# A change to a kernel

A Trainium2 kernel in Tile for eight cores. Each change is traced through the code before it is run; then its result is given, and at the end why.

## The inputs

From the reference program:

~~~python
kernel_name = 'mk_seq_preln_d1_jaxref_r4_f7f46e'
_drawn_inputs = setup_float32
def setup_float32(seed: int=0):
    np.random.seed(seed)
    _w = jnp.asarray
    def _L0_attn_setup():
        import jax, jax.numpy as jnp
        import numpy as np
        B, S, D, N = (16, 512, 256, 16)
        key = jax.random.key(0)
        ks = jax.random.split(key, 8)
        sc = lambda d: 1.0 / np.sqrt(d)
        return {'x': jax.random.normal(ks[0], (B, S, D), jnp.float32), 'WA': jax.random.normal(ks[1], (N, D), jnp.float32) * sc(D), 'WB': jax.random.normal(ks[2], (N, D), jnp.float32) * sc(D), 'WC': jax.random.normal(ks[3], (D, N), jnp.float32) * sc(N), 'WD': jax.random.normal(ks[4], (D, D), jnp.float32) * sc(D), 'bD': jax.random.normal(ks[5], (D,), jnp.float32) * 0.01, 'Wg': jax.random.normal(ks[6], (D, D), jnp.float32) * sc(D), 'bg': jax.random.normal(ks[7], (D,), jnp.float32) * 0.01}
    _L0_attn_in = _L0_attn_setup()
    def _L0_ffn_setup():
        import jax, jax.numpy as jnp
        import numpy as np
        B, S, H = (2, 512, 256)
        E, K, F_EXP, F_SHARED = (16, 2, 128, 256)
        key = jax.random.key(0)
        ks = jax.random.split(key, 9)
        sc = 1.0 / np.sqrt(H)
        scf = 1.0 / np.sqrt(F_EXP)
        scfs = 1.0 / np.sqrt(F_SHARED)
        return {'x': jax.random.normal(ks[0], (B, S, H), dtype=jnp.float32), 'router_w': jax.random.normal(ks[1], (H, E), dtype=jnp.float32) * sc, 'gate_w': jax.random.normal(ks[2], (E, H, F_EXP), dtype=jnp.float32) * sc, 'up_w': jax.random.normal(ks[3], (E, H, F_EXP), dtype=jnp.float32) * sc, 'down_w': jax.random.normal(ks[4], (E, F_EXP, H), dtype=jnp.float32) * scf, 'shared_gate_w': jax.random.normal(ks[5], (H, F_SHARED), dtype=jnp.float32) * sc, 'shared_up_w': jax.random.normal(ks[6], (H, F_SHARED), dtype=jnp.float32) * sc, 'shared_down_w': jax.random.normal(ks[7], (F_SHARED, H), dtype=jnp.float32) * scfs}
    _L0_ffn_in = _L0_ffn_setup()
    _d = {'L0_attn_x': _L0_attn_in['x'], 'L0_attn_WA': _L0_attn_in['WA'], 'L0_attn_WB': _L0_attn_in['WB'], 'L0_attn_WC': _L0_attn_in['WC'], 'L0_attn_WD': _L0_attn_in['WD'], 'L0_attn_bD': _L0_attn_in['bD'], 'L0_attn_Wg': _L0_attn_in['Wg'], 'L0_attn_bg': _L0_attn_in['bg'], 'L0_ffn_router_w': _L0_ffn_in['router_w'], 'L0_ffn_gate_w': _L0_ffn_in['gate_w'], 'L0_ffn_up_w': _L0_ffn_in['up_w'], 'L0_ffn_down_w': _L0_ffn_in['down_w'], 'L0_ffn_shared_gate_w': _L0_ffn_in['shared_gate_w'], 'L0_ffn_shared_up_w': _L0_ffn_in['shared_up_w'], 'L0_ffn_shared_down_w': _L0_ffn_in['shared_down_w']}
    _x0 = _d['L0_attn_x']
    _d['L0_attn_x'] = jax.random.normal(jax.random.fold_in(jax.random.key(0), 1), (16, 512, 256), dtype=_x0.dtype)
    del _x0
    return _d
def setup_float32(seed=0):
    import zlib
    import numpy as np
    out = dict(_drawn_inputs(seed))
    spreads = {}
    factors = {'L0_attn_bD': 7.758, 'L0_attn_bg': 8.0}
    for name, (base, spread) in spreads.items():
        noise = np.random.default_rng([zlib.crc32(name.encode()), seed]).standard_normal(out[name].shape)
        drawn = base * np.exp(spread * noise) if base else spread * noise
        out[name] = jnp.asarray(drawn.astype(out[name].dtype))
    for name, factor in factors.items():
        out[name] = (out[name] * factor).astype(out[name].dtype)
    return out
def setup_inputs():
    return {k: jnp.asarray(v).astype(jnp.bfloat16) for k, v in setup_float32(0).items()}
~~~

## The kernel

This version passes the check below.

~~~python
import concourse.bass as bass
from concourse import mybir
from concourse.libnrt import PhysicalAddress
from concourse.replica_groups import logical_to_physical_core_id, get_dma_mask_from_physical
from concourse.masks import make_identity
BF = mybir.dt.bfloat16
F32 = mybir.dt.float32
I32 = mybir.dt.int32
U32 = mybir.dt.uint32
AF = mybir.ActivationFunctionType
OP = mybir.AluOpType
AX = mybir.AxisListType
ET = mybir.EngineType
E = 16
P = 128
TS = 112
NO = 1024 // (TS + 1)
NT = E + NO
NS = NT * TS
BIG = 8388608.0
def input_shard_spec():
    return {"L0_attn_x": (("core_a", "core_b", "hbm"), None, None)}
def kernel(tc, ins, outs):
    nc = tc.nc
    out = outs[0]
    with (
        tc.sbuf_pool(name="const", bufs=1) as cp,
        tc.sbuf_pool(name="work", bufs=3) as wp,
        tc.sbuf_pool(name="half", bufs=2) as hp,
        tc.sbuf_pool(name="small", bufs=8) as sp,
        tc.sbuf_pool(name="xg", bufs=5) as xp,
    ):
        rx = cp.tile([P, 8, 2, 4, 256], BF, name="rx")
        osb = [cp.tile([P, 4, 256], BF, name=f"osb{h}") for h in range(2)]
        with tc.collective(replica_groups=[list(range(8))], shared_outs=[rx[:]], sems=6) as cc:
            sems = iter(cc.sems)
            def send(pieces):
                sent = [(next(sems), h, slice(j0, j0 + nj)) for h, j0, nj in pieces]
                for arm in tc.SwitchCoreId([ET.Pool], n=128):
                    rank = arm.logical % 8
                    if rank == 0:
                        if sent[0][0] is cc.sems[0]:
                            cc.wait_entry_barrier(synchronizes=[rx[:]])
                    else:
                        dst = PhysicalAddress.from_phys(
                            logical_to_physical_core_id(arm.logical - rank, arm.node_id_4), node_id=arm.node_id_4)
                        mask = get_dma_mask_from_physical(arm.pa.phys, dst.phys)
                        for sem, h, js in sent:
                            cc.remote_dma(rx[:, rank, h, js, :], osb[h][:, js, :], remote_sem=sem,
                                          pid=dst.pnc, routing_id=dst.rid, dma_engine_mask=mask)
                return sent
            def store(sent):
                ov = out[:, :, :].rearrange("(r h) (p j) d -> h r p j d", h=2, p=P)
                for sem, h, js in sent:
                    nc.scalar.dma_start(out=ov[h, 0][:, js, :], in_=osb[h][:, js, :])
                for arm in tc.SwitchCoreId([ET.Pool, ET.SP], n=128):
                    if arm.logical % 8 == 0:
                        inc = 0
                        for r in range(1, 8):
                            src = logical_to_physical_core_id(arm.logical + r, arm.node_id_4)
                            inc += bin(get_dma_mask_from_physical(src, arm.pa.phys)).count("1")
                        for sem, h, js in sent:
                            cc.wait_inc(sem, inc, acquire=[rx[:, :, h, js, :]])
                            nc.sync.dma_start(out=ov[h, 1:8][:, :, js, :].rearrange("r p j d -> p r j d"), in_=rx[:, 1:8, h, js, :])
            with (
                tc.psum_pool(name="psT", bufs=2) as pst,
                tc.psum_pool(name="psM", bufs=4) as psm,
                tc.psum_pool(name="psV", bufs=2) as psv,
            ):
                K(tc, nc, ins, cp, wp, hp, sp, xp, pst, psm, psv, osb, send, store).run()
class K:
    def __init__(self, tc, nc, ins, cp, wp, hp, sp, xp, pst, psm, psv, osb, send, store):
        self.__dict__.update(locals())
    def t(self, shape, dt=BF):
        return self.pst.tile(shape, dt, name="t")
    def m(self, shape, dt=F32):
        return self.psm.tile(shape, dt, name="m")
    def v(self, shape, dt=F32):
        return self.psv.tile(shape, dt, name="v")
    def run(self):
        self.setup()
        self.ln1(0)
        self.zx(0, (0, 1))
        self.scan(0)
        self.ln1(1)
        self.zx(0, (2, 3))
        self.scan(1)
        self.gate(0)
        self.rank(0)
        self.zx(1, range(4))
        self.gate(1)
        self.rank(1)
        self.route(1)
        self.dispatch(1, self.ix)
        self.sel = [slice(e, e + 1) for e in range(E)]
        self.experts([(0, t) for t in range(0, E, 4)])
        self.shared_gu(0)
        self.route(0)
        self.slots(0)
        self.gather(0)
        self.weights(0)
        self.shared_d(0)
        self.slots(1)
        self.weights(1)
        self.experts([(1, t) for t in range(0, E, 4)])
        self.combine(0, (3,))
        self.overflow()
        self.gather(1, (0,))
        s0 = self.send([(0, 0, 2), (0, 2, 2)])
        self.gather(1, (1, 2, 3))
        self.shared_gu(1)
        self.shared_d(1)
        for j in range(4):
            self.combine(1, (j,))
        s2 = self.send([(1, j, 1) for j in range(4)])
        self.store(s0 + s2)
    def setup(self):
        nc, cp, ins = self.nc, self.cp, self.ins
        V = nc.vector
        ident = self.ident = cp.tile([P, P], BF, name="ident")
        make_identity(nc, ident[:])
        mhalf = self.mhalf = cp.tile([P, 4], F32, name="mhalf")
        V.memset(mhalf[:], -0.5)
        warm = cp.tile([P, 512], BF, name="warm")
        V.memset(warm[:], 0.0)
        pwm = self.m([P, 512])
        for i in range(9):
            nc.tensor.matmul(pwm[:], warm[:, 0:128], warm[:], start=True, stop=True)
        wab = cp.tile([48, 256], BF, name="wab")
        V.memset(wab[:], 0.0)
        wb = self.wb = cp.tile([P, 512], BF, name="wb")
        V.memset(wb[:], 0.0)
        wcT = self.wcT = cp.tile([P, 256], BF, name="wcT")
        V.memset(wcT[:], 0.0)
        self.hsx = []
        for b in range(2):
            h = cp.tile([P, 512], BF, name=f"hsx{b}")
            V.memset(h[:], 0.0)
            V.memset(h[0:1, :], 1.0)
            self.hsx.append(h)
        zt = cp.tile([P, 1, 256], BF, name="zt")
        V.memset(zt[:], 0.0)
        dum = cp.tile([1, 1], F32, name="dum")
        nc.scalar.activation(out=dum[:], in_=mhalf[0:1, 0:1], func=AF.Silu)
        ones = self.ones = cp.tile([P, P], BF, name="ones")
        V.memset(ones[:], 1.0)
        tri = self.tri = cp.tile([P, P], BF, name="tri")
        nc.gpsimd.affine_select(out=tri[:], in_=ones[:], pattern=[[1, P]], compare_op=OP.is_gt, fill=0.0,
                                base=0, channel_multiplier=-1)
        ioi = cp.tile([P, 16], I32, name="ioi")
        nc.gpsimd.iota(ioi[:], pattern=[[1, 16]], base=0, channel_multiplier=0)
        iop = cp.tile([P, 1], I32, name="iop")
        nc.gpsimd.iota(iop[:], pattern=[[1, 1]], base=0, channel_multiplier=1)
        self.ioe = cp.tile([P, 16], F32, name="ioe")
        self.late = [V.tensor_copy(out=self.ioe[:], in_=ioi[:])]
        self.iopf = cp.tile([P, 1], F32, name="iopf")
        self.late.append(V.tensor_copy(out=self.iopf[:], in_=iop[:]))
        self.one17 = cp.tile([P, 17], F32, name="one17")
        V.memset(self.one17[:], 1.0)
        self.dse = cp.tile([P, 16], F32, name="dse")
        V.tensor_scalar(out=self.dse[:], in0=self.ioe[:], scalar1=-float(TS), scalar2=float((E - 1) * TS), op0=OP.mult, op1=OP.add)
        self.off = cp.tile([P, 16], BF, name="off")
        V.memset(self.off[:], -(TS + 1) / 2.0 / P)
        io4i = cp.tile([P, 4 * TS], I32, name="io4i")
        nc.gpsimd.iota(io4i[:], pattern=[[1, TS], [0, 4]], base=1, channel_multiplier=0)
        self.io4 = cp.tile([P, 1, TS, 4], BF, name="io4")
        self.late.append(V.tensor_copy(out=self.io4[:, 0].rearrange("p s e -> p (s e)"), in_=io4i[:]))
        self.tq = []
        for b in range(2):
            tq = cp.tile([P, 17], F32, name=f"tq{b}")
            V.memset(tq[:, 0:1], 0.0)
            self.tq.append(tq)
        x = ins["L0_attn_x"]
        xt = self.xt = [cp.tile([P, 4, 256], BF, name=f"xt{b}") for b in range(2)]
        wgd = cp.tile([P, 4, 256], BF, name="wgd")
        wc = cp.tile([P, 2, 16], BF, name="wc")
        rw = self.rw = cp.tile([P, 2, 16], BF, name="rw")
        gw = self.gw = cp.tile([P, 2, E, 128], BF, name="gw")
        uw = self.uw = cp.tile([P, 2, E, 128], BF, name="uw")
        dw = self.dw = cp.tile([P, E, 256], BF, name="dw")
        sgw = self.sgw = cp.tile([P, 2, 2, 128], BF, name="sgw")
        suw = self.suw = cp.tile([P, 2, 2, 128], BF, name="suw")
        sdw = self.sdw = cp.tile([P, 2, 256], BF, name="sdw")
        S, A = nc.sync.dma_start, nc.scalar.dma_start
        for q in range(2):
            S(out=xt[0][:, 2 * q:2 * q + 2, :], in_=x[0].rearrange("(p j) d -> p j d", p=P)[:, 2 * q:2 * q + 2, :])
        S(out=xt[1][:], in_=x[1].rearrange("(p j) d -> p j d", p=P))
        A(out=wab[0:16, :], in_=ins["L0_attn_WA"][:, :])
        A(out=wab[32:48, :], in_=ins["L0_attn_WB"][:, :])
        A(out=wgd[:, 0:2, :], in_=ins["L0_attn_Wg"].rearrange("(c p) d -> p c d", p=P))
        S(out=wgd[:, 2:4, :], in_=ins["L0_attn_WD"].rearrange("(c p) d -> p c d", p=P))
        S(out=wc[:], in_=ins["L0_attn_WC"].rearrange("(c p) n -> p c n", p=P))
        S(out=wb[0:1, 0:256], in_=ins["L0_attn_bg"].rearrange("(a d) -> a d", a=1))
        S(out=wb[0:1, 256:512], in_=ins["L0_attn_bD"].rearrange("(a d) -> a d", a=1))
        S(out=rw[:], in_=ins["L0_ffn_router_w"].rearrange("(c p) e -> p c e", p=P))
        self.xs, self.ys = [], []
        for b in range(2):
            xs = nc.dram_tensor(f"xs{b}", [NS, 256], BF)
            self.xs.append(xs)
            self.ys.append(nc.dram_tensor(f"ys{b}", [NS, 256], BF))
        S(out=sgw[:], in_=ins["L0_ffn_shared_gate_w"].rearrange("(c p) (e f) -> p c e f", p=P, f=128))
        S(out=suw[:], in_=ins["L0_ffn_shared_up_w"].rearrange("(c p) (e f) -> p c e f", p=P, f=128))
        S(out=sdw[:], in_=ins["L0_ffn_shared_down_w"].rearrange("(e p) h -> p e h", p=P))
        for b in range(2):
            S(out=self.ys[b][E * TS:NS, :].rearrange("(p a) d -> p a d", p=TS), in_=zt[0:TS].broadcast_to([TS, NO, 256]))
            n0 = 0 if b else E
            S(out=self.xs[b][n0 * TS:NS, :].rearrange("(p a) d -> p a d", p=TS), in_=zt[0:TS].broadcast_to([TS, NT - n0, 256]))
        for c in range(2):
            S(out=gw[:, c], in_=ins["L0_ffn_gate_w"].rearrange("e (c p) f -> c p e f", p=P)[c])
            S(out=uw[:, c], in_=ins["L0_ffn_up_w"].rearrange("e (c p) f -> c p e f", p=P)[c])
        S(out=dw[:], in_=ins["L0_ffn_down_w"].rearrange("e p h -> p e h"))
        wabT = self.wabT = cp.tile([P, 2, 48], BF, name="wabT")
        wgdT = self.wgdT = cp.tile([P, 2, 512], BF, name="wgdT")
        pa = self.m([P, 2, 48], BF)
        for k in range(2):
            nc.tensor.transpose(pa[:, k, :], wab[:, k * 128:(k + 1) * 128], ident[0:48, 0:48])
        self.late2 = [V.tensor_copy(out=wabT[:], in_=pa[:])]
        for k in range(2):
            pw = self.m([P, 512], BF)
            for q in range(4):
                nc.tensor.transpose(pw[:, q * 128:(q + 1) * 128], wgd[:, q, k * 128:(k + 1) * 128], ident[:])
            if k == 0:
                nc.scalar.copy(out=wgdT[:, k, :], in_=pw[:])
            else:
                self.late2.append(V.tensor_copy(out=wgdT[:, k, :], in_=pw[:]))
        pc = self.m([16, 256], BF)
        for q in range(2):
            nc.tensor.transpose(pc[:, q * 128:(q + 1) * 128], wc[:, q, :], ident[:])
        nc.scalar.copy(out=wcT[32:48, :], in_=pc[:])
        nc.scalar.mul(out=wb[32:48, 256:512], in_=pc[:], mul=-1.0)
        pr = self.m([P, 16])
        for k in range(2):
            nc.tensor.matmul(pr[:], self.ones[:], rw[:, k, :], start=(k == 0), stop=(k == 1))
        self.rwm = cp.tile([P, 16], BF, name="rwm")
        nc.scalar.mul(out=self.rwm[:], in_=pr[:], mul=-1.0 / 256)
        self.x1 = [cp.tile([P, 4, 256], F32, name=f"x1_{b}") for b in range(2)]
        self.xn2 = [cp.tile([P, 4, 256], BF, name=f"xn2_{b}") for b in range(2)]
        self.x2T = [cp.tile([P, 2, 512], BF, name=f"x2T{b}") for b in range(2)]
        self.idx, self.c12, self.emap, self.inc, self.lg, self.m8, self.xT, self.fin, self.novt = ([None] * 2 for _ in range(9))
        self.sh = [[cp.tile([P, 512], BF, name=f"sh{b}{e}") for e in range(2)] for b in range(2)]
        self.mx = [cp.tile([P, 2, 4], F32, name=f"mx{b}") for b in range(2)]
        self.rs2 = [cp.tile([P, 4, 1], F32, name=f"rs2_{b}") for b in range(2)]
        self.x1T = [cp.tile([P, 2, 512], BF, name=f"x1T{b}") for b in range(2)]
        self.xg, self.st, self.ps = {}, {}, {}
        self.zps, self.last_ab, self.pows = [[], []], None, []
        self.scans, self.tms, self.xns, self.xna, self.x2l, self.ranks = [], [], [], [], [], [None, None]
        self.yg2 = cp.tile([P, 8, 256], BF, name="yg2")
        self.yg = [cp.tile([P, 8, 256], BF, name=f"yg{b}") for b in range(2)]
    def stats(self, src, js):
        nc, sp = self.nc, self.sp
        n = len(js)
        st = sp.tile([P, n, 6], F32, name="st")
        mv = sp.tile([P, n, 2], F32, name="mv")
        rs = sp.tile([P, n], F32, name="rs")
        ve = sp.tile([P, n], F32, name="ve")
        for i, j in enumerate(js):
            nc.vector.bn_stats(out=st[:, i, :], in_=src[:, j, :])
            nc.vector.bn_aggr(out=mv[:, i, :], in_=st[:, i, :])
        self.ve = nc.vector.tensor_scalar(out=ve[:], in0=mv[:, :, 1], scalar1=1e-5, scalar2=None, op0=OP.add)
        i = nc.gpsimd.tensor_tensor(out=rs[:], in0=ve[:], in1=self.mhalf[:, 0:n], op=OP.pow)
        self.pows.append(i)
        return mv, rs
    def after(self, inst, prev, reason):
        self.tc.add_manual_dep(inst.ins, prev.ins.name,
                               mybir.DependencyInfo(mybir.DependencyClass.NoSync, mybir.DependencyReason.DATA), reason=reason)
    def ln1(self, b):
        nc, wp, hp = self.nc, self.wp, self.hp
        V = nc.vector
        xt = self.xt[b]
        xn = hp.tile([P, 4, 256], BF, name="xn")
        xT = self.xT[b] = hp.tile([P, 2, 128, 4], BF, name="xT")
        for js in ((0, 1), (2, 3)):
            mv, rs = self.stats(xt, js)
            nc.gpsimd.tensor_scalar(out=self.mx[b][:, 0, js[0]:js[0] + 2], in0=mv[:, :, 0], scalar1=1.0, scalar2=None, op0=OP.mult)
            nc.gpsimd.tensor_scalar(out=self.mx[b][:, 1, js[0]:js[0] + 2], in0=mv[:, :, 0], scalar1=-1.0, scalar2=None, op0=OP.mult)
            for i, j in enumerate(js):
                n = V.tensor_scalar(out=xn[:, j, :], in0=xt[:, j, :], scalar1=mv[:, i, 0:1], scalar2=rs[:, i:i + 1],
                                op0=OP.subtract, op1=OP.mult)
                if b == 1 and js[0]:
                    self.after(n, self.scans[0], "the first half goes first")
                if b == 0 and j == 1:
                    for o in self.late2:
                        self.after(o, n, "the rows go first")
                if b == 0 and j == 3:
                    for o in self.late:
                        self.after(o, n, "the rows go first")
                pt = self.t([P, 2, 128])
                for k in range(2):
                    nc.tensor.transpose(pt[:, k, :], xn[:, j, k * 128:(k + 1) * 128], self.ident[:])
                nc.scalar.copy(out=xT[:, :, :, j], in_=pt[:])
    def zx(self, b, js):
        nc, xT = self.nc, self.xT[b]
        for j in js:
            zp = self.m([P, 512])
            self.zps[b].append(zp)
            i = nc.tensor.matmul(zp[:], xT[:, 0, :, j], self.wgdT[:, 0, :], start=True, stop=False)
            if self.last_ab is not None:
                self.after(i, self.last_ab, "the scan waits for those")
            nc.tensor.matmul(zp[:], xT[:, 1, :, j], self.wgdT[:, 1, :], start=False, stop=False)
    def scan(self, b):
        nc, wp = self.nc, self.wp
        V = nc.vector
        hsx, xT = self.hsx[b], self.xT[b]
        pab = self.t([48, 512], F32)
        xTf = xT[:].rearrange("p k t j -> p k (t j)")
        for k in range(2):
            last = nc.tensor.matmul(pab[:], self.wabT[:, k, :], xTf[:, k, :], start=(k == 0), stop=(k == 1))
        a_sb = wp.tile([48, 512], F32, name="a_sb")
        nc.scalar.activation(out=a_sb[32:48, :], in_=pab[0:16, :], func=AF.Tanh)
        i = V.tensor_tensor_scan(out=hsx[32:48, :], data0=a_sb[32:48, :], data1=pab[32:48, :], initial=0.0,
                             op0=OP.mult, op1=OP.add)
        self.last_ab = last
        self.scans.append(i)
    def gate(self, b):
        nc, wp, sp = self.nc, self.wp, self.sp
        V = nc.vector
        xt, hsx, xT = self.xt[b], self.hsx[b], self.xT[b]
        hv = hsx[:].rearrange("p (t j) -> p t j", j=4)
        zps = self.zps[b]
        x1, xn2 = self.x1[b], self.xn2[b]
        x1v = self.x1T[b][:].rearrange("p k (j t) -> p k j t", j=4)
        for js in ((0, 1), (2, 3)):
            for j in js:
                vp = self.v([P, 256])
                zp = zps[j]
                nc.tensor.matmul(vp[:], self.ident[:], xt[:, j, :], start=True, stop=False)
                nc.tensor.matmul(zp[:], hv[:, :, j], self.wb[:], start=False, stop=True)
                nc.tensor.matmul(vp[:], hv[:, :, j], self.wcT[:], start=False, stop=True)
                th = wp.tile([P, 256], F32, name="th")
                nc.scalar.activation(out=th[:], in_=zp[:, 0:256], func=AF.Tanh, scale=0.5)
                tm = wp.tile([P, 256], F32, name="tm")
                i = V.scalar_tensor_tensor(out=tm[:], in0=th[:], scalar=1.0, in1=zp[:, 256:512], op0=OP.subtract, op1=OP.mult)
                self.tms.append(i)
                if b == 1:
                    self.after(i, self.xns[0], "the first half goes first")
                V.scalar_tensor_tensor(out=x1[:, j, :], in0=tm[:], scalar=-0.5, in1=vp[:], op0=OP.mult, op1=OP.add)
                xb = wp.tile([P, 256], BF, name="xb")
                if j % 2:
                    last = V.tensor_scalar(out=xb[:], in0=x1[:, j, :], scalar1=self.mx[b][:, 0, j:j + 1], scalar2=None, op0=OP.subtract)
                else:
                    nc.scalar.activation(out=xb[:], in_=x1[:, j, :], func=AF.Identity, bias=self.mx[b][:, 1, j:j + 1])
                pt = self.t([P, 2, 128])
                for k in range(2):
                    nc.tensor.transpose(pt[:, k, :], xb[:, k * 128:(k + 1) * 128], self.ident[:])
                x2l = nc.scalar.copy(out=x1v[:, :, j, :], in_=pt[:])
            mv, rs = self.stats(x1, js)
            if b == 0 and js[0] == 0:
                self.after(self.scans[1], self.ve, "the first half goes first")
            nm = sp.tile([P, 1], F32, name="nm")
            V.scalar_tensor_tensor(out=nm[:], in0=mv[:, 0, 0:1], scalar=-1.0, in1=rs[:, 0:1], op0=OP.mult, op1=OP.mult)
            nc.gpsimd.tensor_scalar(out=self.rs2[b][:, js[0]:js[0] + 2, 0], in0=rs[:], scalar1=1.0, scalar2=None, op0=OP.mult)
            for i, j in enumerate(js):
                if i == 0:
                    xna = nc.scalar.activation(out=xn2[:, j, :], in_=x1[:, j, :], func=AF.Identity, scale=rs[:, 0:1], bias=nm[:])
                    self.after(xna, x2l, "the router goes first")
                else:
                    nc.gpsimd.tensor_scalar(out=xn2[:, j, :], in0=x1[:, j, :], scalar1=mv[:, i, 0:1], scalar2=rs[:, i:i + 1],
                                            op0=OP.subtract, op1=OP.mult)
        self.xns.append(last)
        self.xna.append(xna)
        self.x2l.append(x2l)
    def x2t(self, b):
        nc = self.nc
        x2v = self.x2T[b][:].rearrange("p k (j t) -> p k j t", j=4)
        for j in range(4):
            pt = self.t([P, 2, 128])
            for k in range(2):
                nc.tensor.transpose(pt[:, k, :], self.xn2[b][:, j, k * 128:(k + 1) * 128], self.ident[:])
            nc.scalar.copy(out=x2v[:, :, j, :], in_=pt[:])
    def rank(self, b):
        nc, wp, hp = self.nc, self.wp, self.hp
        V = nc.vector
        x1v = self.x1T[b][:].rearrange("p k (j t) -> p k j t", j=4)
        lp = self.t([P, 4, 16], F32)
        for j in range(4):
            for k in range(2):
                nc.tensor.matmul(lp[:, j, :], x1v[:, k, j, :], self.rw[:, k, :], start=(k == 0), stop=False, skip_group_check=True)
                self.logit = nc.tensor.matmul(lp[:, j, :], x1v[:, k, j, :], self.rwm[:], start=False, stop=(k == 1), skip_group_check=True)
        lg = self.lg[b] = hp.tile([P, 4, 17], F32, name="lg")
        m8 = self.m8[b] = hp.tile([P, 4, 8], F32, name="m8")
        i8 = hp.tile([P, 4, 8], U32, name="i8")
        for j in range(4):
            V.max(out=m8[:, j, :], in_=lp[:, j, :])
            V.max_index(out=i8[:, j, :], in_max=m8[:, j, :], in_values=lp[:, j, :])
        i = nc.scalar.copy(out=lg[:, :, 0:16], in_=lp[:])
        if b == 1:
            self.after(self.xna[1], i, "the router goes first")
        ef = hp.tile([P, 8, 1], F32, name="ef")
        V.tensor_copy(out=ef[:, :, 0].rearrange("p (k j) -> p k j", k=2), in_=i8[:, :, 0:2].rearrange("p j k -> p k j"))
        mk = hp.tile([P, 8, 16], BF, name="mk")
        self.mki = V.tensor_tensor(out=mk[:], in0=ef[:].broadcast_to([P, 8, 16]),
                        in1=self.ioe[:].rearrange("p (o e) -> p o e", o=1).broadcast_to([P, 8, 16]), op=OP.is_equal)
        cu = self.t([P, 80], F32)
        nc.tensor.matmul(cu[:, 64:80], self.ones[:], self.off[:], start=True, stop=False, skip_group_check=True)
        for c in range(8):
            nc.tensor.matmul(cu[:, 64:80], self.ones[:], mk[:, c, :], start=False, stop=(c == 7), skip_group_check=True)
        cr = self.t([P, 64], F32)
        for k in range(2):
            mkf = mk[:, 4 * k:4 * k + 4, :].rearrange("p j e -> p (j e)")
            nc.tensor.matmul(cr[:], self.tri[:], mkf, start=(k == 0), stop=False, skip_group_check=True)
            for s in range(1, 4):
                i = nc.tensor.matmul(cr[:, 16 * s:64], self.ones[:], mkf[:, 0:64 - 16 * s], start=False, stop=(k == 1 and s == 3),
                                 skip_group_check=True)
        self.ranked = i
        self.ranks[b] = cu, cr, ef, mk
        if b == 0:
            sel = wp.tile([P, 64], BF, name="sel")
            mkv = mk[:].rearrange("p (k j) e -> p k (j e)", k=2)
            V.tensor_tensor(out=sel[:], in0=mkv[:, 0], in1=mkv[:, 1], op=OP.add)
            self.sl = hp.tile([P, 4, 1, 16], BF, name="sl")
            V.scalar_tensor_tensor(out=self.sl[:, :, 0, :], in0=cr[:].rearrange("p (j e) -> p j e", j=4), scalar=1.0,
                                   in1=sel[:].rearrange("p (j e) -> p j e", j=4), op0=OP.add, op1=OP.mult)
            cus, crs = hp.tile([P, 80], F32, name="cus"), hp.tile([P, 64], F32, name="crs")
            nc.scalar.copy(out=cus[:, 64:80], in_=cu[:, 64:80])
            nc.scalar.copy(out=crs[:], in_=cr[:])
            self.ranks[b] = cus, crs, ef, mk
    def route(self, b):
        nc, wp, hp = self.nc, self.wp, self.hp
        V = nc.vector
        cu, cr, ef, mk = self.ranks[b]
        crv = cr[:].rearrange("p (o j e) -> p o j e", o=1, j=4)
        mkv = mk[:].rearrange("p (k j) e -> p k j e", k=2)
        mp = wp.tile([P, 2, 4, 16], F32, name="mp")
        i = V.tensor_tensor(out=mp[:], in0=mkv, in1=crv.broadcast_to([P, 2, 4, 16]), op=OP.mult)
        if b == 0:
            self.after(i, self.lasto, "not urgent")
        pf = wp.tile([P, 8], F32, name="pf")
        V.tensor_reduce(out=pf[:], in_=mp[:].rearrange("p k j e -> p (k j) e"), axis=AX.X, op=OP.add)
        ps = self.ps[b] = hp.tile([P, 8], F32, name="ps")
        V.scalar_tensor_tensor(out=ps[:], in0=ef[:, :, 0], scalar=float(TS), in1=pf[:], op0=OP.mult, op1=OP.add)
        if b == 1:
            ix = self.ix = hp.tile([P, 8], U32, name="ix")
            ov = wp.tile([P, 8], F32, name="ov")
            V.tensor_scalar(out=ov[:], in0=pf[:], scalar1=float(TS), scalar2=4096.0, op0=OP.is_ge, op1=OP.mult)
            self.fin[1] = V.tensor_tensor(out=ix[:], in0=ps[:], in1=ov[:], op=OP.add)
            cus, crs = hp.tile([P, 80], F32, name="cus"), hp.tile([P, 64], F32, name="crs")
            nc.scalar.copy(out=cus[:, 64:80], in_=cu[:, 64:80])
            nc.scalar.copy(out=crs[:], in_=cr[:])
            self.ranks[b] = cus, crs, ef, mk
    def slots(self, b):
        nc, wp, hp = self.nc, self.wp, self.hp
        V = nc.vector
        cu, cr, ef, mk = self.ranks[b]
        tq = self.tq[b]
        i = V.tensor_scalar(out=tq[:, 1:17], in0=cu[:, 64:80], scalar1=1.0 / TS, scalar2=BIG, op0=OP.mult, op1=OP.add)
        self.after(i, self.lasto, "not urgent")
        V.tensor_scalar(out=tq[:, 1:17], in0=tq[:, 1:17], scalar1=-BIG, scalar2=0.0, op0=OP.add, op1=OP.max)
        inc = hp.tile([P, 17], F32, name="inc")
        V.tensor_tensor_scan(out=inc[:], data0=self.one17[:], data1=tq[:], initial=0.0, op0=OP.mult, op1=OP.add)
        dl = wp.tile([P, 1, 16], F32, name="dl")
        V.scalar_tensor_tensor(out=dl[:, 0, :], in0=inc[:, 0:16], scalar=float(TS), in1=self.dse[:], op0=OP.mult, op1=OP.add)
        pm = wp.tile([P, 1, 4, 16], F32, name="pm")
        V.scalar_tensor_tensor(out=pm[:, 0], in0=cr[:].rearrange("p (j e) -> p j e", j=4), scalar=float(TS),
                               in1=dl[:].broadcast_to([P, 4, 16]), op0=OP.is_ge, op1=OP.mult)
        mp = wp.tile([P, 2, 4, 16], F32, name="mp")
        V.tensor_tensor(out=mp[:], in0=mk[:].rearrange("p (k j) e -> p k j e", k=2), in1=pm[:].broadcast_to([P, 2, 4, 16]), op=OP.mult)
        pf = wp.tile([P, 8], F32, name="pf")
        V.tensor_reduce(out=pf[:], in_=mp[:].rearrange("p k j e -> p (k j) e"), axis=AX.X, op=OP.add)
        idx = self.idx[b] = hp.tile([P, 8], U32, name="idx")
        V.tensor_tensor(out=idx[:], in0=self.ps[b][:], in1=pf[:], op=OP.add)
        self.inc[b] = inc
    def dispatch(self, b, idx):
        nc = self.nc
        for c in range(8):
            j = c % 4
            i = nc.gpsimd.indirect_dma_start(out=self.xs[b][:, :], out_offset=bass.IndirectOffsetOnAxis(ap=idx[:, c:c + 1], axis=0),
                                             in_=self.xn2[b][:, j, :], in_offset=None, bounds_check=NS - 1, oob_is_err=False)
            self.tc.declare_no_dep(i.ins, group=f"dispatch{b}", reason="each token's slots are its own")
            self.tc.add_to_no_dep_group(f"dispatch{b}", i.ins)
    def weights(self, b):
        nc, wp, hp = self.nc, self.wp, self.hp
        V = nc.vector
        inc, lg, m8 = self.inc[b], self.lg[b], self.m8[b]
        if b == 1:
            nv = self.nov = hp.tile([1, 1], I32, name="nv")
            i = V.tensor_tensor(out=nv[:], in0=self.inc[0][0:1, 16:17], in1=inc[0:1, 16:17], op=OP.add)
            self.after(i, self.lasto, "not urgent")
        i = V.tensor_copy(out=lg[:, :, 16:17], in_=m8[:, :, 1:2])
        self.after(i, self.lasto, "not urgent")
        t0 = wp.tile([P, 4, 17], F32, name="t0")
        V.tensor_tensor(out=t0[:], in0=m8[:, :, 0:1].broadcast_to([P, 4, 17]), in1=lg[:], op=OP.subtract)
        V.tensor_tensor(out=t0[:], in0=t0[:], in1=self.rs2[b][:].broadcast_to([P, 4, 17]), op=OP.mult)
        nc.scalar.activation(out=t0[:], in_=t0[:], func=AF.Tanh, scale=0.5)
        V.tensor_scalar(out=t0[:], in0=t0[:], scalar1=1.0, scalar2=None, op0=OP.add)
        V.reciprocal(out=t0[:], in_=t0[:])
        V.tensor_scalar(out=t0[:], in0=t0[:], scalar1=2.0, scalar2=-1.0, op0=OP.mult, op1=OP.add)
        c12 = self.c12[b] = hp.tile([P, 2, 4], F32, name="c12")
        sm = wp.tile([P, 4], F32, name="sm")
        V.tensor_reduce(out=sm[:], in_=t0[:, :, 0:16], axis=AX.X, op=OP.add)
        V.reciprocal(out=c12[:, 0, :], in_=sm[:])
        V.tensor_tensor(out=c12[:, 1, :], in0=t0[:, :, 16], in1=c12[:, 0, :], op=OP.mult)
    def emaps(self):
        nc, wp, hp = self.nc, self.wp, self.hp
        V = nc.vector
        for b in range(2):
            le = wp.tile([1, 16, E - 1], F32, name="le")
            V.tensor_tensor(out=le[:], in0=self.inc[b][0:1, 1:E].rearrange("p (o e) -> p o e", o=1).broadcast_to([1, 16, E - 1]),
                            in1=self.ioe[0:1, :].rearrange("p (t o) -> p t o", o=1).broadcast_to([1, 16, E - 1]), op=OP.is_le)
            el = wp.tile([1, 16], F32, name="el")
            V.tensor_reduce(out=el[:], in_=le[:], axis=AX.X, op=OP.add)
            em = self.emap[b] = hp.tile([1, 16], I32, name="em")
            V.tensor_copy(out=em[:], in_=el[:])
    def shared_gu(self, b):
        nc, wp = self.nc, self.wp
        x2T = self.x2T[b]
        for e in range(2):
            gp, up = self.m([P, 512]), self.m([P, 512])
            for k in range(2):
                nc.tensor.matmul(gp[:], self.sgw[:, k, e, :], x2T[:, k, :], start=(k == 0), stop=(k == 1))
            for k in range(2):
                nc.tensor.matmul(up[:], self.suw[:, k, e, :], x2T[:, k, :], start=(k == 0), stop=(k == 1))
            sg = wp.tile([P, 512], BF, name="sgs")
            nc.scalar.activation(out=sg[:], in_=gp[:], func=AF.Silu)
            nc.vector.tensor_tensor(out=self.sh[b][e][:], in0=sg[:], in1=up[:], op=OP.mult)
    def shared_d(self, b):
        nc = self.nc
        for q in range(2):
            ys = self.v([P, 2, 256])
            for e in range(2):
                for i in range(2):
                    j = 2 * q + i
                    nc.tensor.matmul(ys[:, i, :], self.sh[b][e][:, j * 128:(j + 1) * 128], self.sdw[:, e, :],
                                     start=(e == 0 and i == 0), stop=(e == 1 and i == 1), skip_group_check=True)
            x1v = self.x1[b][:, 2 * q:2 * q + 2, :]
            nc.vector.tensor_tensor(out=x1v, in0=ys[:], in1=x1v, op=OP.add)
    def overflow(self):
        nc = self.nc
        nov = nc.values_load(self.nov[0:1, 0:1], engines=[ET.PE, ET.Activation, ET.DVE, ET.SP, ET.Pool], min_val=0, max_val=2 * NO,
                             skip_runtime_bounds_check_because="a count of tiles that 2 * NO bounds")
        with self.tc.If(nov > 0):
            self.emaps()
            for b in range(2):
                _, es = nc.values_load_multi_w_load_instructions(
                    self.emap[b][0:1, 0:NO], engines=[ET.PE], min_val=0, max_val=E - 1,
                    skip_runtime_bounds_check_because="a count of experts, clamped to E - 1 when written")
                self.sel = [None] * E + [bass.ds(r, 1) for r in es]
                self.dispatch(b, self.idx[b])
                self.load(b, range(E, NT, 4))
                self.experts([(b, t) for t in range(E, NT, 4)])
            self.yg[0] = self.yg2
            self.gather(0)
            self.combine(0, range(4))
    def load(self, b, tiles):
        xv = self.xs[b][:, :].rearrange("(t p) d -> p t d", p=TS)
        for t0 in tiles:
            n = min(4, NT - t0)
            xg = self.xp.tile([P, 4, 256], BF, name="xg")
            i = self.nc.sync.dma_start(out=xg[0:TS, 0:n, :], in_=xv[:, t0:t0 + n, :])
            if t0 < E:
                self.after(i, self.lasts, "the slots' rows come late")
                self.lasts = i
            self.xg[b, t0] = xg
    def experts(self, groups):
        n = len(groups)
        for i in range(n + 2):
            if i < n:
                self.ex_t(*groups[i])
            if 1 <= i <= n:
                self.ex_gu(*groups[i - 1])
            if i >= 2:
                self.ex_d(*groups[i - 2])
                b, t = groups[i - 2]
                if (b, t) == (0, 0):
                    self.x2t(0)
                if (b, t) == (1, 4):
                    self.x2t(1)
                if b == 1 and t in (0, 4, 8):
                    self.combine(0, (t // 4,), self.lasty)
                for b, t in {(0, 4): ((1, 0), (1, 4)), (0, 8): ((1, 8),), (0, 12): ((1, 12),)}.get(groups[i - 2], ()):
                    self.load(b, (t,))
    def ex_t(self, b, t0):
        nc, wp = self.nc, self.wp
        n = min(4, NT - t0)
        if b == 0 and t0 < E:
            return self.ex_o(t0)
        xg = self.xg[b, t0]
        pt = self.t([P, 2, 4, 128])
        for q in range(n):
            for k in range(2):
                nc.tensor.transpose(pt[:, k, q, 0:TS], xg[0:TS, q, k * 128:(k + 1) * 128], self.ident[0:TS, 0:TS])
        xsT = self.xsT = wp.tile([P, 2, 4, 128], BF, name="xsT")
        nc.scalar.copy(out=xsT[:, 0, 0:n, 0:TS], in_=pt[:, 0, 0:n, 0:TS])
        (nc.scalar.copy if b == 1 and t0 < E else nc.vector.tensor_copy)(out=xsT[:, 1, 0:n, 0:TS], in_=pt[:, 1, 0:n, 0:TS])
        self.st[b, t0] = xsT
    def ex_o(self, e0):
        nc, wp = self.nc, self.wp
        oh = wp.tile([P, 4, TS, 4], BF, name="oh")
        first = nc.vector.tensor_tensor(out=oh[:], in0=self.sl[:, :, :, e0:e0 + 4].broadcast_to([P, 4, TS, 4]),
                                in1=self.io4[:].broadcast_to([P, 4, TS, 4]), op=OP.is_equal)
        self.lasto = first
        self.after(first, self.fin[1] if e0 > 4 else self.mki if e0 else self.xns[1], "the second half is waited for")
        xsT = wp.tile([P, 2, 4, 128], BF, name="xsT")
        for k in range(2):
            pt = self.v([P, TS, 4])
            for j in range(4):
                i = nc.tensor.matmul(pt[:].rearrange("p s e -> p (s e)"), self.xn2[0][:, j, k * 128:(k + 1) * 128],
                                 oh[:, j].rearrange("p s e -> p (s e)"), start=(j == 0), stop=(j == 3))
                if e0 == 0 and j == 0:
                    self.after(i, self.logit, "the second half is waited for")
            (nc.vector.tensor_copy if k and e0 else nc.scalar.copy)(out=xsT[:, k, :, 0:TS], in_=pt[:].rearrange("p s e -> p e s"))
        self.st[0, e0] = xsT
    def ex_gu(self, b, t0):
        nc, wp, sel = self.nc, self.wp, self.sel
        n = min(4, NT - t0)
        xsT = self.st[b, t0]
        gp, up = self.m([P, 4, 128]), self.m([P, 4, 128])
        for w, o in ((self.gw, gp), (self.uw, up)):
            for q in range(n):
                for k in range(2):
                    nc.tensor.matmul(o[:, q, 0:TS], w[:, k, sel[t0 + q], :], xsT[:, k, q, 0:TS], start=(k == 0), stop=(k == 1))
        sg = wp.tile([P, 4, 128], BF, name="sg")
        nc.scalar.activation(out=sg[:, 0:n, 0:TS], in_=gp[:, 0:n, 0:TS], func=AF.Silu)
        h = wp.tile([P, 4, 128], BF, name="h")
        nc.vector.tensor_tensor(out=h[:, 0:n, 0:TS], in0=sg[:, 0:n, 0:TS], in1=up[:, 0:n, 0:TS], op=OP.mult)
        self.st[b, t0] = h
    def ex_d(self, b, t0):
        nc, wp, sel = self.nc, self.wp, self.sel
        n = min(4, NT - t0)
        h = self.st[b, t0]
        yv = self.ys[b][:, :].rearrange("(t p) d -> p t d", p=TS)
        yo = self.xp.tile([P, 4, 256], BF, name="yo")
        for q in range(0, n, 2):
            m = min(2, n - q)
            yp = (self.t if b == 0 and t0 < E else self.v)([P, 2, 256], F32)
            for i in range(m):
                nc.tensor.matmul(yp[0:TS, i, :], h[:, q + i, 0:TS], self.dw[:, sel[t0 + q + i], :], start=True, stop=True)
            if q:
                self.lasty = nc.vector.tensor_copy(out=yo[0:TS, q:q + m, :], in_=yp[0:TS, 0:m])
            else:
                nc.scalar.copy(out=yo[0:TS, q:q + m, :], in_=yp[0:TS, 0:m])
        i = nc.sync.dma_start(out=yv[:, t0:t0 + n, :], in_=yo[0:TS, 0:n, :])
        if t0 < E:
            if (b, t0) != (0, 0):
                self.after(i, self.lasts, "the slots' rows come late")
            self.lasts = i
    def gather(self, b, js=range(4)):
        nc = self.nc
        for j in js:
            for k in range(2):
                c = 4 * k + j
                nc.gpsimd.indirect_dma_start(out=self.yg[b][:, c, :], out_offset=None, in_=self.ys[b][:, :],
                                             in_offset=bass.IndirectOffsetOnAxis(ap=self.idx[b][:, c:c + 1], axis=0))
    def combine(self, b, js, prev=None):
        nc, wp = self.nc, self.wp
        for j in js:
            ac = wp.tile([P, 256], F32, name="ac")
            i = nc.vector.scalar_tensor_tensor(out=ac[:], in0=self.yg[b][:, j, :], scalar=self.c12[b][:, 0, j:j + 1],
                                           in1=self.x1[b][:, j, :], op0=OP.mult, op1=OP.add)
            if prev is not None:
                self.after(i, prev, "not urgent")
            if j:
                self.after(i, self.lastc, "in this order")
            self.lastc = nc.vector.scalar_tensor_tensor(out=self.osb[b][:, j, :], in0=self.yg[b][:, 4 + j, :],
                                           scalar=self.c12[b][:, 1, j:j + 1], in1=ac[:], op0=OP.mult, op1=OP.add)
~~~

## The check

Each version is built for the chip and then run in the instruction-level simulator with its race detector on. The run must end, and the outputs must be finite and agree with the reference within bounds. A version can fail by a data race, a semaphore race, a deadlock, NaN or inf, wrong values, a read of memory that it has not written, or a refusal by the build. The simulator fills memory that was never written with NaN and refuses most reads of bytes that still belong to an earlier tile. Tile gives a tile its slot at its first write; tiles of one tag take their slots in the order in which the code first writes them, while other ready work may be reordered; a deadlock over slots is found when the kernel is built. The race detector takes semaphore waits and drains, with what follows from them, as order. Queue order serves between TensorE's matmuls and transposes, except in the row-tile case below; on another engine it does not order a compute instruction's write after an earlier compute instruction's read, whatever the distance. It also counts as data races, when nothing orders them, two engines on one PSUM bank and 32-partition quadrant, reads included; two matmuls from different row tiles of one tiling mode into one bank and quadrant; and two Pool instructions in which different Q7 cores both read or both write the same 16 partitions, the cores being counted from each operand's start partition. A wait on an engine's compute instruction covers its earlier compute instructions. Most reads of SBUF or PSUM bytes last written under another tensor's name are refused, padding included.

## Change 1, to the kernel above

~~~diff
--- before.py
+++ after.py
@@ -91,23 +91,20 @@
         self.gate(1)
         self.rank(1)
         self.route(1)
-        self.dispatch(1, self.ix)
+        self.dispatch(1)
         self.sel = [slice(e, e + 1) for e in range(E)]
         self.experts([(0, t) for t in range(0, E, 4)])
         self.shared_gu(0)
         self.route(0)
-        self.slots(0)
+        self.shared_d(0)
+        self.overflow()
         self.gather(0)
         self.weights(0)
-        self.shared_d(0)
-        self.slots(1)
         self.weights(1)
         self.experts([(1, t) for t in range(0, E, 4)])
         self.combine(0, (3,))
-        self.overflow()
-        self.gather(1, (0,))
         s0 = self.send([(0, 0, 2), (0, 2, 2)])
-        self.gather(1, (1, 2, 3))
+        self.gather(1)
         self.shared_gu(1)
         self.shared_d(1)
         for j in range(4):
@@ -244,7 +241,7 @@
         self.xg, self.st, self.ps = {}, {}, {}
         self.zps, self.last_ab, self.pows = [[], []], None, []
         self.scans, self.tms, self.xns, self.xna, self.x2l, self.ranks = [], [], [], [], [], [None, None]
-        self.yg2 = cp.tile([P, 8, 256], BF, name="yg2")
+        self.cus = cp.tile([P, 2, 16], F32, name="cus")
         self.yg = [cp.tile([P, 8, 256], BF, name=f"yg{b}") for b in range(2)]
     def stats(self, src, js):
         nc, sp = self.nc, self.sp
@@ -410,10 +407,10 @@
             self.sl = hp.tile([P, 4, 1, 16], BF, name="sl")
             V.scalar_tensor_tensor(out=self.sl[:, :, 0, :], in0=cr[:].rearrange("p (j e) -> p j e", j=4), scalar=1.0,
                                    in1=sel[:].rearrange("p (j e) -> p j e", j=4), op0=OP.add, op1=OP.mult)
-            cus, crs = hp.tile([P, 80], F32, name="cus"), hp.tile([P, 64], F32, name="crs")
-            nc.scalar.copy(out=cus[:, 64:80], in_=cu[:, 64:80])
+            crs = hp.tile([P, 64], F32, name="crs")
+            nc.scalar.copy(out=self.cus[:, b, :], in_=cu[:, 64:80])
             nc.scalar.copy(out=crs[:], in_=cr[:])
-            self.ranks[b] = cus, crs, ef, mk
+            self.ranks[b] = None, crs, ef, mk
     def route(self, b):
         nc, wp, hp = self.nc, self.wp, self.hp
         V = nc.vector
@@ -426,24 +423,23 @@
             self.after(i, self.lasto, "not urgent")
         pf = wp.tile([P, 8], F32, name="pf")
         V.tensor_reduce(out=pf[:], in_=mp[:].rearrange("p k j e -> p (k j) e"), axis=AX.X, op=OP.add)
-        ps = self.ps[b] = hp.tile([P, 8], F32, name="ps")
+        ix = self.idx[b] = hp.tile([P, 8], U32, name="ix")
+        ps = self.ps[b] = hp.tile([P, 8], F32, name="ps") if b else ix
         V.scalar_tensor_tensor(out=ps[:], in0=ef[:, :, 0], scalar=float(TS), in1=pf[:], op0=OP.mult, op1=OP.add)
         if b == 1:
-            ix = self.ix = hp.tile([P, 8], U32, name="ix")
             ov = wp.tile([P, 8], F32, name="ov")
             V.tensor_scalar(out=ov[:], in0=pf[:], scalar1=float(TS), scalar2=4096.0, op0=OP.is_ge, op1=OP.mult)
             self.fin[1] = V.tensor_tensor(out=ix[:], in0=ps[:], in1=ov[:], op=OP.add)
-            cus, crs = hp.tile([P, 80], F32, name="cus"), hp.tile([P, 64], F32, name="crs")
-            nc.scalar.copy(out=cus[:, 64:80], in_=cu[:, 64:80])
+            crs = hp.tile([P, 64], F32, name="crs")
+            nc.scalar.copy(out=self.cus[:, b, :], in_=cu[:, 64:80])
             nc.scalar.copy(out=crs[:], in_=cr[:])
-            self.ranks[b] = cus, crs, ef, mk
+            self.ranks[b] = None, crs, ef, mk
     def slots(self, b):
         nc, wp, hp = self.nc, self.wp, self.hp
         V = nc.vector
-        cu, cr, ef, mk = self.ranks[b]
+        _, cr, ef, mk = self.ranks[b]
         tq = self.tq[b]
-        i = V.tensor_scalar(out=tq[:, 1:17], in0=cu[:, 64:80], scalar1=1.0 / TS, scalar2=BIG, op0=OP.mult, op1=OP.add)
-        self.after(i, self.lasto, "not urgent")
+        V.tensor_scalar(out=tq[:, 1:17], in0=self.cus[:, b, :], scalar1=1.0 / TS, scalar2=BIG, op0=OP.mult, op1=OP.add)
         V.tensor_scalar(out=tq[:, 1:17], in0=tq[:, 1:17], scalar1=-BIG, scalar2=0.0, op0=OP.add, op1=OP.max)
         inc = hp.tile([P, 17], F32, name="inc")
         V.tensor_tensor_scan(out=inc[:], data0=self.one17[:], data1=tq[:], initial=0.0, op0=OP.mult, op1=OP.add)
@@ -456,11 +452,10 @@
         V.tensor_tensor(out=mp[:], in0=mk[:].rearrange("p (k j) e -> p k j e", k=2), in1=pm[:].broadcast_to([P, 2, 4, 16]), op=OP.mult)
         pf = wp.tile([P, 8], F32, name="pf")
         V.tensor_reduce(out=pf[:], in_=mp[:].rearrange("p k j e -> p (k j) e"), axis=AX.X, op=OP.add)
-        idx = self.idx[b] = hp.tile([P, 8], U32, name="idx")
-        V.tensor_tensor(out=idx[:], in0=self.ps[b][:], in1=pf[:], op=OP.add)
+        V.tensor_tensor(out=self.idx[b][:], in0=self.ps[b][:], in1=pf[:], op=OP.add)
         self.inc[b] = inc
-    def dispatch(self, b, idx):
-        nc = self.nc
+    def dispatch(self, b):
+        nc, idx = self.nc, self.idx[b]
         for c in range(8):
             j = c % 4
             i = nc.gpsimd.indirect_dma_start(out=self.xs[b][:, :], out_offset=bass.IndirectOffsetOnAxis(ap=idx[:, c:c + 1], axis=0),
@@ -471,10 +466,6 @@
         nc, wp, hp = self.nc, self.wp, self.hp
         V = nc.vector
         inc, lg, m8 = self.inc[b], self.lg[b], self.m8[b]
-        if b == 1:
-            nv = self.nov = hp.tile([1, 1], I32, name="nv")
-            i = V.tensor_tensor(out=nv[:], in0=self.inc[0][0:1, 16:17], in1=inc[0:1, 16:17], op=OP.add)
-            self.after(i, self.lasto, "not urgent")
         i = V.tensor_copy(out=lg[:, :, 16:17], in_=m8[:, :, 1:2])
         self.after(i, self.lasto, "not urgent")
         t0 = wp.tile([P, 4, 17], F32, name="t0")
@@ -524,22 +515,26 @@
             x1v = self.x1[b][:, 2 * q:2 * q + 2, :]
             nc.vector.tensor_tensor(out=x1v, in0=ys[:], in1=x1v, op=OP.add)
     def overflow(self):
-        nc = self.nc
-        nov = nc.values_load(self.nov[0:1, 0:1], engines=[ET.PE, ET.Activation, ET.DVE, ET.SP, ET.Pool], min_val=0, max_val=2 * NO,
-                             skip_runtime_bounds_check_because="a count of tiles that 2 * NO bounds")
-        with self.tc.If(nov > 0):
+        nc, wp = self.nc, self.wp
+        mc, nv = wp.tile([1, 1], F32, name="mc"), wp.tile([1, 1], I32, name="nv")
+        i = nc.vector.tensor_reduce(out=mc[:], in_=self.cus[0:1].rearrange("p b e -> p (b e)"), axis=AX.X, op=OP.max)
+        self.after(i, self.lasto, "not urgent")
+        nc.vector.tensor_scalar(out=nv[:], in0=mc[:], scalar1=(TS + 1) / 2.0, scalar2=None, op0=OP.add)
+        most = nc.values_load(nv[0:1, 0:1], engines=[ET.PE, ET.Activation, ET.DVE, ET.SP, ET.Pool], min_val=0, max_val=512,
+                              skip_runtime_bounds_check_because="a count of a half's 512 tokens")
+        with self.tc.If(most > TS):
+            for b in range(2):
+                self.slots(b)
             self.emaps()
             for b in range(2):
                 _, es = nc.values_load_multi_w_load_instructions(
                     self.emap[b][0:1, 0:NO], engines=[ET.PE], min_val=0, max_val=E - 1,
-                    skip_runtime_bounds_check_because="a count of experts, clamped to E - 1 when written")
+                    skip_runtime_bounds_check_because="a count of 15 experts at most")
                 self.sel = [None] * E + [bass.ds(r, 1) for r in es]
-                self.dispatch(b, self.idx[b])
+                self.dispatch(b)
                 self.load(b, range(E, NT, 4))
                 self.experts([(b, t) for t in range(E, NT, 4)])
-            self.yg[0] = self.yg2
-            self.gather(0)
-            self.combine(0, range(4))
+            self.sel = [slice(e, e + 1) for e in range(E)]
     def load(self, b, tiles):
         xv = self.xs[b][:, :].rearrange("(t p) d -> p t d", p=TS)
         for t0 in tiles:
~~~

### Trace

1. The diff, hunk by hunk.
   - `run`: `dispatch(1)` loses its index argument. `slots(0)`, `slots(1)` and the late `overflow()` go; `overflow()` now sits after `shared_d(0)`, before `gather(0)`, both `weights` and the second half's experts. `gather(1)` becomes one call after the first `send`.
   - `setup`: `yg2` (8·256·2 = 4096 bytes) goes; `cus` [P, 2, 16] F32 (128 bytes) comes.
   - `rank`, `route`: the counts are copied to `self.cus[:, b, :]`; tag `ix` gets two tiles, and `ps[0]` is `ix` itself.
   - `slots`: reads `cus`, rewrites `idx[b]` in place, drops one `after`.
   - `weights`: the `nv` sum goes.
   - `overflow`: new `mc` and `nv`, condition `most > TS`, `slots` inside the If, no re-gather or re-combine, `sel` restored.

2. Is the new condition equivalent to "some expert overflows"? `off` is -(113)/2/128 = -113/256, and 113 takes seven bits, so bf16 holds it exactly. Summed over 128 partitions it gives -56.5, so `cu` holds count - 56.5. `mc` is the maximum over 32 values and `nv` = mc + 56.5, a whole number. At count 112 the test 112 > 112 fails; at 113 it holds. In `slots`, (113 - 56.5)/112 = 0.504 rounds to 1 and (112 - 56.5)/112 = 0.496 rounds to 0. Both thresholds agree. `max_val=512` bounds a half's tokens per expert.

3. Who writes `cus` before the reduction? `nc.scalar.copy(out=self.cus[:, b, :], in_=cu[:, 64:80])` runs for b = 0 in `rank(0)` and for b = 1 in `route(1)`, both before `overflow`. Partition 0 of both rows is filled under that name. ScalarE may read PSUM, and the reduction runs along the free dimension from SBUF. `mc` is F32, and `nv` is an I32 SBUF output. Legal on each count.

4. Are the indices right when the If is skipped? For b = 0, `idx[0]` is ef·112 + pf, written straight to U32 from integer-valued fp32. For b = 1, `ix` is ps + ov, where ov is 4096 only if pf ≥ 112. With every count ≤ 112 no rank reaches 112, so ov is 0 and each index is below 1792. `gather` then reads rows that `ex_d` stored for tiles 0..15. The skipped branch leaves no index unwritten.

5. When the If is taken, does `slots` start from the right base? For b = 1, `ps[1]` is a separate tile without the 4096, and idx becomes ps + pf. For b = 0, `ps[0]` is `idx[0]`; out and in0 name the same elements in the same order, and `slots(0)` runs once. Tag `ix` has two tiles in `hp`, bufs 2, so neither displaces the other; `ps` has one. `crs`, `mk` and `ef` have two each. The in-place add closes.

6. Does the overflow work reach the gathers? `gather(0)` and `gather(1)` now follow the If in code. Rows from 1792 on of both `ys` are zero-filled in setup and, if the branch runs, stored by `ex_d`. `combine(0, ...)` comes once, after `gather(0)` and `shared_d(0)`. The removed re-combine was needed only because the first combine used to precede the overflow. Tile tracks these DRAM accesses except inside the dispatch group.

7. The second `dispatch(1)` writes `xs[1]` after the loads of tiles 0..12. Could that change rows still to be read? Those loads put the rows in SBUF before the If; the redispatch is ordered against them as a write after a read, since the no-dep group covers dispatches only. Tokens already placed write the same bytes to the same rows; overflow tokens go to rows ≥ 1792, loaded afterwards.

8. Slots of tag `xg`, five in number. `experts` of the first half calls `load` for (1,0), (1,4), (1,8), (1,12); their readers, `ex_t(1, ...)`, now come after the If. Four slots are therefore held through it. Inside, `load(b, range(16, 25, 4))` writes three tiles, 16, 20 and 24, before any of their readers in code. Does that lock? Tile 16 takes the fifth slot. Tile 20's DMA on SP needs a free one. `ex_t(0, 16)` needs only tile 16, `ident`, a `t` bank and an `xsT` slot; nothing in it waits for tile 20. Its transposes on TensorE can be scheduled while the SP load waits, and release the slot. Tile 20 then takes it, `ex_t(0, 20)` releases it, and tile 24 follows; b = 1 repeats this. First writes stay in code order. With slots drawn from whichever is free this advances. A strict rotation would ask for the slot of (1,0), whose reader is beyond the If, but slots are handed out from a free pool.

9. Other pools at the If. `t`, `m` and `v` hold nothing that is read later: `cu` and `cr` of both halves were copied out, `zps` was consumed in `gate`, and `shared_d(0)` finished with `v`. `yo` is released by its store. `xsT` and `h` of the first half are consumed.

10. Python state after the If. `self.sel = [slice(e, e + 1) ...]` restores static indices for `experts([(1, ...)])`. `lasts` is untouched inside, since t0 ≥ 16, and still names the load of (1,12). `lasty` changes inside, but `ex_d(1, 0)` sets it anew before `combine(0, (0,), self.lasty)`. `lasto` is set in the first experts loop. Two NoSync edges now point from after the If to before it: `weights` to `lasto`, and the store of (1,0) to `lasts`. Both point backwards in code, so no cycle forms; how the builder records them across blocks is not in the printed lines.

11. `weights` still unpacks `self.inc[b]`, which `slots` sets while the If body is traced; the Python object exists and is no longer used there. No tile first written inside the branch is read outside it. `emap` and `inc` stay inside.

12. `send` before `gather(1)`: the first send needs `osb[0]`, complete after `combine(0, (3,))`, and the gather does not depend on it. `combine(1, ...)` follows both. No semaphore count changes, since the pieces are still 2 + 4 = 6. SBUF falls by about 4 KiB.

13. Weighing. The riskiest new access is the write of `xg` tile 20 inside the If with four tiles held across it; the independent `ex_t` of tile 16 and the free pool close it. The edges across the If leave a smaller doubt. Indices, thresholds and initial writes hold in both branches. The forecast is a pass, with a slot deadlock at the build as the most likely alternative.

Verdict before the run: it passes the check (chance of passing: 66 in 100).

### Result

The version deadlocked.

~~~text
concourse.bass_interp.DeadlockException: Deadlock detected!
Tile xg_1063 (needed by I-981, BassTileConditionalBlock from kernel.py::525) is waiting for a slot of tag 'xg' (without tag= or offset=, a tile's tag is its name) of pool 'xg' (bufs=5); only 4 of that tag's slots are held (by xg_884, xg_886, xg_920, xg_932), but this control-flow block can't start until as many are free as its body uses.
If the tiles on a line above must be live at the same time, raise bufs= for their tag or give some of them another tag.
Core 0, ins I-1338, InstDMACopy from kernel.py::636 deadlocked waiting for instruction I-1177, InstDMACopy from kernel.py::626 to complete in instruction I-1338
Core 0, ins I-1338, InstDMACopy from kernel.py::636 deadlocked waiting for instruction I-1152, InstDMACopy from kernel.py::626 to complete in instruction I-1338
Core 0, ins I-1338, InstDMACopy from kernel.py::636 deadlocked waiting for instruction I-994, InstTensorTensor from kernel.py::455 to complete in instruction I-1338
Core 0, ins I-1341, InstDMACopy from kernel.py::636 deadlocked waiting for instruction I-994, InstTensorTensor from kernel.py::455 to complete in instruction I-1341
Core 0, ins I-1344, InstDMACopy from kernel.py::636 deadlocked waiting for instruction I-1152
~~~

## Trying a fix

Step 8 treated the If as if its body could interleave with the held slots. The message denies that: four of the five `xg` slots are held, likely by the loads of (1,0) to (1,12), and the block starts only with as many free as its body uses. `self.load(b, range(E, NT, 4))` needs more than one.

~~~diff
--- before.py
+++ after.py
@@ -540,5 +540,5 @@
         for t0 in tiles:
             n = min(4, NT - t0)
-            xg = self.xp.tile([P, 4, 256], BF, name="xg")
+            xg = self.xp.tile([P, 4, 256], BF, name="xg") if t0 < E else self.wp.tile([P, 4, 256], BF, name="xo")
             i = self.nc.sync.dma_start(out=xg[0:TS, 0:n, :], in_=xv[:, t0:t0 + n, :])
             if t0 < E:
~~~

Tag `xo` is first written inside the If, so its three slots in `wp` are free when the block starts, and the held `xg` tiles no longer matter. Each half loads three tiles, and the second half's reuse slots that `ex_t` releases. SBUF grows by 3 times 2048 bytes, against 4096 saved by dropping `yg2`; the total should stay below the limit. Another tag held across the If with too few slots left for the tiles that the body first writes would be a hidden second fault, but none was found. Chance of passing: 77 in 100.

The patched version passed the check.

The run confirms that separate slots for the body's loads let the build finish; the patched version was not run on a chip. The patch cures the fault and keeps the second half's early loads ahead of the If. It costs three slots of 2048 bytes per partition. Moving those loads behind `self.overflow()` would also free the slots, but was not run. The result does not show whether the branch was taken.

## Why change 1 failed

Tile schedules an If as one discrete unit, and the message adds that the unit starts only with its slots free. The readers of the held tiles cannot go first: `ex_t` in the body and `ex_t` after it both write tag `t`, whose first writes keep code order. Before the change, `overflow()` stood behind those readers, so the loads' slots had been released by then.

On a chip. The build stops while the instructions are being ordered, so no program exists and nothing reaches a chip.

The trace in hindsight. Step 8 found the right place, the right tag and the four held slots, then closed it wrongly. It wrote "Tile 16 takes the fifth slot" and let `ex_t(0, 16)` release that slot while tile 20's load waited for it. It never asked what the block as a whole needs before it may start.

That a Tile If is not interleaved with outside work pointed that way, and so did the three loads in a row before the body's first `ex_t`. The exact start condition comes from the message.

Step 13 repeats the error by naming the free pool as what closes the risk, though it does rank a slot deadlock as the likeliest alternative. Step 10 counts two NoSync edges across the If, but `weights` runs for both halves after it, so there are three with the store of (1, 0); the deadlock does not turn on that, and the patched version passed with those edges in place. Of the steps that decide whether the move is sound, 2, 4 and 6 hold on a recount.

To carry over. When a conditional block is moved between the first write of pooled tiles and their readers, count the slots of each tag held across it and compare what is left with the slots that the body's first writes take. The block needs those slots free, for tiles first written in its body, before it starts, so a release inside the body comes too late to let it start.
